# A change to a kernel

A Trainium2 kernel in raw Bass. Each change is traced through the code before it is run; then its result is given, and at the end why.

## The inputs

From the reference program:

~~~python
kernel_name = 'mk_vit_tower_d1_tok_img1024_r4_e19257'
~~~

The reference program's inputs, by name, type and shape:

~~~text
x: float32 [32, 3, 64, 64]
L0_tok_W: float32 [256, 768]
L0_tok_b: float32 [256]
L0_tok_pos_emb: float32 [16, 256]
L0_attn_W_kqv: float32 [256, 768]
L0_attn_b_kqv: float32 [768]
L0_attn_W_proj: float32 [256, 256]
L0_attn_b_proj: float32 [256]
L0_attn_slopes: float32 [16]
L0_ffn_fast_b: float32 [16, 16]
L0_ffn_w_fc: float32 [1024, 256]
L0_ffn_w_proj: float32 [256, 1024]
L0_ffn_u: float32 [1024, 16]
L0_ffn_v: float32 [16, 256]
L0_ffn_gate: float32 []
~~~

## The kernel

This version passes the check below. Parts that the changes do not touch are left out, as marked.

~~~python
from contextlib import ExitStack
import numpy as np
import concourse.bass as bass
from concourse import mybir
F32 = mybir.dt.float32
F32R = mybir.dt.float32r
BF16 = mybir.dt.bfloat16
ALU = mybir.AluOpType
ACT = mybir.ActivationFunctionType
AX = mybir.AxisListType
P = 128
IMAGES, CH, IMG, PATCH = 32, 3, 64, 16
SIDE = IMG // PATCH
S = SIDE * SIDE
TOK = IMAGES * S
FEAT = CH * PATCH * PATCH
E = 256
H, D = 16, 16
HID, RANK = 1024, 16
KF, KE, KH = FEAT // P, E // P, HID // P
HALVES = 2
HT = TOK // HALVES
BH = HT // P
BLOCKS = TOK // P
IPB = P // S
HPG = P // D
GRP = H // HPG
PAIR = 32
PAIRS_H = HT // PAIR
PPB = P // PAIR
IMG_H = HT // S
QUAD = 4
NEG_INF = -1e30
EPS = 1e-5
ROUND = 1.5 * 2.0 ** 23 + 2.0 ** 14
SCORES = GRP * IMG_H
COPIES = P // RANK
C_ID = 0
C_DUO = C_ID + P
C_QUAD = C_DUO + 2
C_REL = C_QUAD + QUAD
C_NEG = C_REL + S
C_IMG = C_NEG + S
C_SLOPE = C_IMG + 2
C_SEL = C_SLOPE + HPG
C_GATE = C_SEL + S
C_LOW = C_GATE + 1
C_QB = C_LOW + 1
C_KB = C_QB + GRP
C_VB = C_KB + GRP
C_END = C_VB + GRP
def build_program(nc, head, pos, tail, consts, w_q, w_k, w_v, w_fc, w_mlp, w_proj, proj_bias, u_t0, v_t0,
                  out):
    with ExitStack() as ctx:
        def sb(name, shape, dt=F32):
            return ctx.enter_context(nc.sbuf_tensor(name, shape, dt))
        def sem(name):
            return ctx.enter_context(nc.semaphore(name))
        psum = ctx.enter_context(nc.psum_tensor("psum", [P, 8, 512], F32))
        bank = [psum[:, i, :] for i in range(8)]
        head_sb = sb("head_sb", [P, KF, HT + E])
        tail_sb = sb("tail_sb", [P, BH, KF, P])
        pos_sb = sb("pos_sb", [S + 1, P + E])
        posb = sb("posb", [P, E])
        const_sb = sb("const_sb", [P, C_END])
        kqv_sb = sb("kqv_sb", [P, 3, KE, E])
        proj_sb = sb("proj_sb", [P, KE, E])
        proj_bias_sb = sb("proj_bias_sb", [P, E])
        fc_sb = sb("fc_sb", [P, KH, E])
        mlp_sb = sb("mlp_sb", [P, KE, HID])
        u_sb = sb("u_sb", [P, KH, RANK])
        v_sb = sb("v_sb", [RANK, E + RANK])
        vf_sb = sb("vf_sb", [P, KE, RANK])
        scale_row = sb("scale_row", [P, E])
        ident = const_sb[:, C_ID:C_ID + P]
        duo_mask = const_sb[:, C_DUO:C_DUO + 2]
        quad_mask = const_sb[:, C_QUAD:C_QUAD + QUAD]
        rel = const_sb[:, C_REL:C_REL + S]
        neg = const_sb[:, C_NEG:C_NEG + S]
        img_mask = const_sb[:, C_IMG:C_IMG + 2]
        slope = const_sb[:, C_SLOPE:C_SLOPE + HPG]
        select = const_sb[:, C_SEL:C_SEL + S]
        gate = const_sb[:, C_GATE:C_GATE + 1]
        low_rows = const_sb[:, C_LOW:C_LOW + 1]
        q_bias = const_sb[:, C_QB:C_QB + GRP]
        k_bias = const_sb[:, C_KB:C_KB + GRP]
        v_bias = const_sb[:, C_VB:C_END]
        ones = nc.const_aps.tensor(1.0, [P, 2 * HT], BF16)
        table_junk = sb("table_junk", [P, 1])
        eps_sb = sb("eps_sb", [P, 1])
        minus_two = sb("minus_two", [P, 1])
        abs_junk = sb("abs_junk", [P, HID], BF16)
        select_r = sb("select_r", [P, HPG, S], F32R)
        alibi = sb("alibi", [P, HPG, S])
        bias_t = sb("bias_t", [P, HPG, S], F32R)
        kqv_hi = sb("kqv_hi", [P, 3, KE, E], F32R)
        kqv_lo = sb("kqv_lo", [P, 3, KE, E], F32R)
        v_hi = sb("v_hi", [P, KE, COPIES * RANK], F32R)
        v_lo = sb("v_lo", [P, KE, COPIES * RANK], F32R)
        fc_sum = sb("fc_sum", [P, KH])
        mlp_sum = sb("mlp_sum", [P, KE])
# ... lines 102 to 105 left out
        mlp_whole = sb("mlp_whole", [P, KE, HID])
        fc_low, mlp_low = (w[:, :, :].rearrange("p m e -> p (m e)").bitcast(BF16).rearrange("p (w two) -> p w two", two=2)[
            :, :, 0].rearrange("p (m e) -> p m e", e=n) for w, n in ((fc_whole, E), (mlp_whole, HID)))
        fc_t = sb("fc_t", [P, KE, HID], F32R)
        mlp_t = sb("mlp_t", [P, KH, E], F32R)
        u_scaled = sb("u_scaled", [P, KH, RANK])
        u_fold = sb("u_fold", [P, KH // 4, 2, 2, 4, RANK], F32R)
        u_t = sb("u_t", [P, KH // 4, 2, P], F32R)
        h1 = sb("h1", [P, BLOCKS, E])
# ... lines 115 to 122 left out
        z2t_hi, z2t_lo = zt_hi, zt_lo
# ... lines 124 to 133 left out
        srec = sb("srec", [P, HALVES, SCORES])
        y_duo = sb("y_duo", [P, 2, GRP, BH, PPB, PAIR])
        yt = sb("yt", [P, HALVES, GRP, HT])
        low_t = sb("low_t", [P, HALVES, HT], F32R)
        RING, PART_RING = 4, 3
        relu = head_sb[:, :, :].rearrange("p k t -> p (k t)")[:, 0:PART_RING * 512].rearrange(
            "p (r a t) -> p r a t", r=PART_RING, a=2)
        sq = kqv_sb[:, :, :, :].rearrange("p w k n -> p (w k n)").rearrange("p (r a t) -> p r a t", r=PART_RING,
                                                                                  a=2)
        sq_hi = sb("sq_hi", [P, RING, 2, HT], F32R)
        sq_lo = sb("sq_lo", [P, RING, 2, HT], F32R)
        out_sb = tail_sb[:, :, :, :].rearrange("p b k t -> p (b k t)")[:, 0:BLOCKS * E].rearrange(
            "p (b e) -> p b e", b=BLOCKS)
        tok_ps = [bank[b][:, 0:E] for b in range(BLOCKS)]
        pos_ps = bank[6][:, 0:E]
        zt_ps = [bank[4], bank[5]]
        q_ps = [bank[6], bank[3]]
        k_ps = [bank[7], bank[7]]
        v_ps = [bank[0], bank[6]]
        s_ps = [psum[:, 1:3, 0:HT], psum[:, 4:6, 0:HT]]
        vf_ps = bank[3][:, 0:KE * RANK]
        row_ps = bank[3][:, E:2 * E]
        y_ps = [psum[:, 0:4, 0:HT], psum[:, 4:8, 0:HT]]
        o_ps = [bank[b][:, 0:E] for b in (4, 5, 4, 5)]
        fct_ps = psum[:, 6:8, :]
        ut_ps = bank[0]
        mlpt_ps = [psum[:, i:i + 2, :] for i in (0, 6)]
        z2t_ps = [bank[2], bank[3]]
        low_ps = [bank[2][:, 0:HT], bank[4][:, 0:HT]]
        FCB = [bank[i] for i in (0, 1, 2, 0, 5, 1, 2, 0)]
        mlp_ps = [bank[7][:, 0:E], bank[7][:, E:2 * E], bank[3][:, 0:E], bank[6][:, 0:E]]
        head_in = [sem(f"head_in{i}") for i in range(KF)]
        pos_in = sem("pos_in")
        tail_in = [sem(f"tail_in{i}") for i in range(BH)]
        const_in = sem("const_in")
        q_in, k_in, v_in = sem("q_in"), sem("k_in"), sem("v_in")
        fc_in = [sem(f"fc_in{i}") for i in range(2)]
        mlp_in = [sem(f"mlp_in{i}") for i in range(KE)]
        u_in, v0_in = sem("u_in"), sem("v0_in")
# ... lines 173 to 191 left out
        fct_ready = sem("fct_ready")
        mlpt_turned = sem("mlpt_turned")
        mlpt_ready = sem("mlpt_ready")
        vf_done, vf_copied = sem("vf_done"), sem("vf_copied")
# ... lines 196 to 214 left out
        k_copied = sem("k_copied")
# ... lines 216 to 218 left out
        v_copied = sem("v_copied")
        s_done = sem("s_done")
        max_ready = sem("max_ready")
        shift_ready = sem("shift_ready")
# ... lines 223 to 227 left out
        y_done = sem("y_done")
        duo_ready = sem("duo_ready")
        yt_ready = sem("yt_ready")
        o_done = sem("o_done")
        h2_ready = sem("h2_ready")
        bn2 = sem("bn2")
        var2 = sem("var2")
        std2 = sem("std2")
        rstd2 = sem("rstd2")
        z2_ready = sem("z2_ready")
        z2t_turned = sem("z2t_turned")
        z2t_hi_ready = sem("z2t_hi_ready")
        z2t_lo_ready = sem("z2t_lo_ready")
        low_done = sem("low_done")
        low_hi_ready = sem("low_hi_ready")
        low_ready = sem("low_ready")
        fc_done = sem("fc_done")
        relu_ready = sem("relu_ready")
        sq_ready = sem("sq_ready")
        sq_hi_ready = sem("sq_hi_ready")
        sq_lo_ready = sem("sq_lo_ready")
        mlp_step = sem("mlp_step")
        mlp_tile = sem("mlp_tile")
        out_scaled = sem("out_scaled")
        out_pool, out_dve = sem("out_pool"), sem("out_dve")
        block = ctx.enter_context(nc.Block())
        WARM_PRODUCTS = 7
        STEPS = KH // 2
        LAST = KF - 2
        Q, K, V = 0, 1, 2
        @block.sync
        def _(sp):
            for k in range(KF):
                sp.dma_start(head_sb[:, k, :], head[:, k, :]).then_inc(head_in[k], 16)
            sp.dma_start(tail_sb[:, 0, :, :], tail[:, 0, :, :]).then_inc(tail_in[0], 16)
            sp.dma_start(const_sb[:, :], consts).then_inc(const_in, 16)
            sp.dma_start(tail_sb[:, 1, :, :], tail[:, 1, :, :]).then_inc(tail_in[1], 16)
            sp.dma_start(kqv_sb[:, K, :, :], w_k).then_inc(k_in, 16)
            sp.dma_start(kqv_sb[:, Q, :, :], w_q).then_inc(q_in, 16)
# ... lines 267 to 274 left out
            sp.dma_start(u_sb[:, :, :], u_t0).then_inc(u_in, 16)
            sp.dma_start(proj_sb[:, :, :], w_proj).then_inc(proj_in, 16)
            for b in range(BLOCKS):
                if b < BH:
# ... lines 279 to 284 left out
        def _(pe):
            def embed(k, b):
                lhs = head_sb[:, k, b * P:(b + 1) * P] if b < BH else tail_sb[:, b - BH, k, :]
                return pe.matmul(tok_ps[b], lhs, head_sb[:, k, HT:HT + E], start=k == 0, stop=k == KF - 1)
            def turn(f, src, dst, ready, signal):
                for b in range(BH):
                    pe.wait_ge(ready, f * BH + b + 1)
                    for k in range(KE):
                        mm = pe.transpose(dst[:, k * HT + b * P:k * HT + (b + 1) * P],
                                          src[:, f * BH + b, k * P:(k + 1) * P], ident)
                mm.then_inc(signal, 1)
# ... lines 296 to 308 left out
            def query(f):
                qkv(f, Q, q_ps, q_w_hi, q_w_lo, q_done)
            def key(f):
                qkv(f, K, k_ps, k_w_hi, k_w_lo, k_done)
            def value(f):
                pe.wait_ge(v_w_hi, 1)
                pe.wait_ge(v_w_lo, 1)
                pe.wait_ge(zt_hi_ready, f + 1)
                pe.wait_ge(zt_lo_ready, f + 1)
                for b in range(BH):
                    t = slice(b * P, (b + 1) * P)
                    for k in range(KE):
                        hi, lo = kqv_hi[:, V, k, :], kqv_lo[:, V, k, :]
                        for i, (part, w) in enumerate(((zt_hi, hi), (zt_hi, lo), (zt_lo, hi))):
                            mm = pe.matmul(v_ps[f][:, b * E:(b + 1) * E], part[f][:, k, t], w,
                                           start=k == 0 and i == 0, stop=k == KE - 1 and i == 2)
                mm.then_inc(v_done, 1)
            def score_bias(f):
                pe.wait_ge(alibi_step, 5)
                pe.wait_ge(select_done, 1)
                for r in range(2):
                    rows = slice(r * 64, (r + 1) * 64)
                    bias = bias_t[rows, :, :].rearrange("p (o h) s -> p o (h s)", o=1)
                    pe.matmul(s_ps[f][:, r, :], select_r[rows, :, :].rearrange("p h s -> p (h s)"),
                              bias.broadcast_to([64, BH, HPG * S]), start=True, stop=False, skip_group_check=True)
            def scores(f):
                pe.wait_ge(q_copied, f + 1)
                pe.wait_ge(k_spread_act, f + 1)
                pe.wait_ge(k_spread_dve, f + 1)
                pe.wait_ge(k_spread_pool, f + 1)
                for b in range(BH):
                    for g in range(GRP):
                        c = (b * GRP + g) * QUAD * S
                        for j in range(PPB):
                            n = b * PPB + j
                            for i in range(2):
                                for r in range(2):
                                    rows = slice(r * 64, (r + 1) * 64)
                                    mm = pe.matmul(
                                        s_ps[f][j * PAIR:(j + 1) * PAIR, r, c:c + QUAD * S],
                                        q_pad[rows, f, g * PAIRS_H + n, 2 * i:2 * i + 2, :],
                                        k_spread[rows, f, g * IMG_H + 2 * n + i, :, :],
                                        start=False, stop=True, skip_group_check=True)
                mm.then_inc(s_done, 1)
            def values(f):
                pe.wait_ge(v_copied, f + 1)
                for b in range(BH):
                    pe.wait_ge(pt_ready, f * BH + b + 1)
                    for g in range(GRP):
                        for i in range(QUAD):
                            r, h = divmod(2 * i, QUAD)
                            c = (g * BH + b) * 2 * PAIR
                            e = g * P + i * PAIR
                            for j in range(PPB):
                                keys = slice(j * PAIR, (j + 1) * PAIR)
                                mm = pe.matmul(y_ps[f][i * PAIR:(i + 1) * PAIR, j, c:c + 2 * PAIR],
                                               v_sb2[keys, f, b, e:e + PAIR],
                                               prob_t[keys, f, r, b, g * QUAD + h:g * QUAD + h + 2, :],
                                               start=True, stop=True)
                mm.then_inc(y_done, 1)
            def project(f, b):
                pe.wait_ge(proj_in, 16)
                pe.wait_ge(yt_ready, f + 1)
                for g in range(GRP):
                    mm = pe.matmul(o_ps[f * BH + b], yt[:, f, g, b * P:(b + 1) * P], proj_sb[:, g, :],
                                   start=g == 0, stop=g == GRP - 1)
                mm.then_inc(o_done, 1)
            def fold_v():
                pe.wait_ge(v0_in, 16)
                for k in range(KE):
                    mm = pe.matmul(vf_ps[:, k * RANK:(k + 1) * RANK], v_sb[:, k * P:(k + 1) * P], v_sb[:, E:E + RANK],
                                   start=True, stop=True)
                mm.then_inc(vf_done, 1)
            def spread_scale():
                pe.wait_ge(mlp_scaled, 1)
                for m in range(KE):
                    mm = pe.matmul(row_ps[:, m * P:(m + 1) * P], mlp_scale[:, 0, m:m + 1].broadcast_to([P, P]), ident,
                                   start=True, stop=True)
                mm.then_inc(row_done, 1)
            def turn_u():
                pe.wait_ge(u_step, 4)
                for i in range(KH // 4):
                    for a in range(2):
                        c = (2 * i + a) * P
                        mm = pe.transpose(ut_ps[:, c:c + P],
                                          u_fold[:, i, a, :, :, :].rearrange("p q k r -> p (q k r)").bitcast(F32), ident)
                mm.then_inc(ut_turned, 1)
            def turn_fc(i):
                pe.wait_ge(ident_half, 1)
                pe.wait_ge(fc_rounded, KH // 2 * (i + 1))
                for k in range(KE):
                    for m in range(4):
                        mm = pe.matmul(fct_ps[:, k, m * P:(m + 1) * P], fc_low[:, 4 * i + m, k * P:(k + 1) * P],
                                       ident_bf[:, :], start=True, stop=True)
                mm.then_inc(fct_turned, 1)
            def turn_mlp(i):
                pe.wait_ge(mlp_rounded, KE)
                for m in range(4):
                    h = slice((4 * i + m) * P, (4 * i + m + 1) * P)
                    for o in range(KE):
                        c = (m % 2 * KE + o) * P
                        mm = pe.matmul(mlpt_ps[i][:, m // 2, c:c + P], mlp_low[:, o, h], ident_bf[:, :],
                                       start=True, stop=True)
                mm.then_inc(mlpt_turned, 1)
            def low_rank(f):
                pe.wait_ge(fold_step, 2)
                pe.wait_ge(z2t_hi_ready, f + 1)
                pe.wait_ge(z2t_lo_ready, f + 1)
                for k in range(KE):
                    for i, (w, part) in enumerate(((v_hi, z2t_hi), (v_hi, z2t_lo), (v_lo, z2t_hi))):
                        mm = pe.matmul(low_ps[f], w[:, k, :], part[f][:, k, :],
                                       start=k == 0 and i == 0, stop=k == KE - 1 and i == 2)
                mm.then_inc(low_done, 1)
            def hidden_main(f, j, parts=(z2t_hi, z2t_lo)):
                n = f * STEPS + j
                pe.wait_ge(fct_ready, j // 2 + 1)
                pe.wait_ge(z2t_hi_ready, f + 1)
                if z2t_lo in parts:
                    pe.wait_ge(z2t_lo_ready, f + 1)
                for a in range(2):
                    m = 2 * j + a
                    for k in range(KE):
                        for part in parts:
                            pe.matmul(FCB[n][:, a * HT:(a + 1) * HT], fc_t[:, k, m * P:(m + 1) * P], part[f][:, k, :],
                                      start=a == 0 and k == 0 and part is z2t_hi, stop=False, skip_group_check=True)
            def hidden_low(f, *steps):
                pe.wait_ge(ut_ready, 1)
                pe.wait_ge(low_ready, f + 1)
                for a in range(2):
                    for j in steps:
                        rows = slice(j % 2 * 64, (j % 2 + 1) * 64)
                        mm = pe.matmul(FCB[f * STEPS + j][:, a * HT:(a + 1) * HT], u_t[rows, j // 2, a, :],
                                       low_t[rows, f, :], start=False, stop=True, skip_group_check=True)
                        if a == 1:
                            mm.then_inc(fc_done, 1)
            def hidden(f, j):
                hidden_main(f, j)
                hidden_low(f, j)
            def mlp_out(f, j):
                n = f * STEPS + j
                pe.wait_ge(sq_hi_ready, n + 1)
                pe.wait_ge(sq_lo_ready, n + 1)
                last = j == STEPS - 1
                order = [(a, b) for b in range(BH) for a in range(2)] if last else \
                    [(a, b) for a in range(2) for b in range(BH)]
                for a, b in order:
                    for i, part in enumerate((sq_hi, sq_lo)):
                        mm = pe.matmul(mlp_ps[f * BH + b], part[:, n % RING, a, b * P:(b + 1) * P],
                                       mlp_t[:, 2 * j + a, :],
                                       start=j == 0 and a == 0 and i == 0 and (b == 0 or f == 1),
                                       stop=last and a == 1 and i == 1, skip_group_check=True)
                    if last and a == 1 and b == 0:
                        mm.then_inc(mlp_tile, 1)
                mm.then_inc(mlp_step, 1)
            for _ in range(WARM_PRODUCTS):
                pe.matmul(bank[7][:, 0:2 * HT], ones[:, 0:P], ones, start=True, stop=True)
            pe.wait_ge(pos_in, 16)
            pe.matmul(pos_ps, pos_sb[:, 0:P], pos_sb[:, P:P + E], start=True, stop=True).then_inc(pos_done, 1)
            for k in range(LAST):
                pe.wait_ge(head_in[k], 16)
                for b in range(BH):
                    embed(k, b)
            for b in range(BH):
                for k in range(LAST, KF):
                    pe.wait_ge(head_in[k], 16)
                    mm = embed(k, b)
                mm.then_inc(tok_done, 1)
            pe.wait_ge(tail_in[0], 16)
# ... lines 477 to 487 left out
            turn(1, z, zt_ps[1], z1_ready, zt_turned)
            value(0)
            score_bias(0)
            scores(0)
            pe.wait_ge(k_copied, 1)
            key(1)
            query(1)
            pe.wait_ge(shift_ready, 1)
            pe.wait_ge(v_copied, 1)
            turn_u()
            score_bias(1)
            scores(1)
            value(1)
            pe.wait_ge(ut_ready, 1)
            pe.wait_ge(q_copied, 2)
            values(0)
            pe.wait_ge(v_copied, 2)
            pe.wait_ge(k_copied, 2)
            turn_fc(0)
            pe.wait_ge(duo_ready, 3)
            fold_v()
            pe.wait_ge(shift_ready, 2)
            project(0, 0)
            project(0, 1)
            turn_mlp(0)
            pe.wait_ge(fct_ready, 1)
            turn_fc(1)
            turn(0, z, z2t_ps[0], z2_ready, z2t_turned)
            pe.wait_ge(vf_copied, 1)
            spread_scale()
            pe.wait_ge(mlpt_ready, 1)
            hidden_main(0, 0, (z2t_hi,))
            hidden_main(0, 1, (z2t_hi,))
            low_rank(0)
            hidden_main(0, 0, (z2t_lo,))
            hidden_main(0, 1, (z2t_lo,))
            pe.wait_ge(fct_ready, 2)
            values(1)
            hidden_low(0, 0, 1)
            hidden(0, 2)
            pe.wait_ge(relu_ready, 2)
            hidden(0, 3)
            pe.wait_ge(duo_ready, 6)
            turn_mlp(1)
            project(1, 0)
            project(1, 1)
            pe.wait_ge(mlpt_ready, 2)
            mlp_out(0, 0)
            pe.wait_ge(row_copied, 1)
            turn(1, z, z2t_ps[1], z2_ready, z2t_turned)
            mlp_out(0, 1)
            hidden_main(1, 0, (z2t_hi,))
            hidden_main(1, 1, (z2t_hi,))
            low_rank(1)
            hidden_main(1, 0, (z2t_lo,))
            hidden_main(1, 1, (z2t_lo,))
            hidden_low(1, 0, 1)
            pe.wait_ge(relu_ready, 6)
            hidden(1, 2)
            mlp_out(0, 2)
            pe.wait_ge(relu_ready, 8)
            hidden(1, 3)
            mlp_out(0, 3)
            mlp_out(1, 0)
            mlp_out(1, 1)
            mlp_out(1, 2)
            mlp_out(1, 3)
        @block.scalar
        def _(act):
            act.dma_start(pos_sb[:, :], pos).then_inc(pos_in, 16)
            act.wait_ge(eps_set, 1)
            nc.scalar.activation(table_junk[:, :], eps_sb[:, :], ACT.Sqrt)
            def norm_std(b, which, var_ready, std_ready):
                act.wait_ge(var_ready, b + 1)
                nc.scalar.activation(std[:, which, b:b + 1], mv[:, which, b, 1:2], ACT.Sqrt,
                                     bias=eps_sb[:, 0:1]).then_inc(std_ready, 1)
            def weight_high(which, arrived, ready):
                act.wait_ge(arrived, 16)
                nc.scalar.activation(kqv_hi[:, which, :, :], kqv_sb[:, which, :, :], ACT.Copy).then_inc(ready, 1)
            def copy_out(dst, src, turned, count, ready):
                act.wait_ge(turned, count)
                nc.scalar.activation(dst, src, ACT.Copy).then_inc(ready, 1)
            def mlp_sums(o):
                act.wait_ge(mlp_in[o], 16)
                if o > 0:
                    act.wait_ge(mlp_summed, o)
                nc.scalar.activation(abs_junk[:, :], mlp_sb[:, o, :], ACT.Abs,
                                     accum_out=mlp_sum[:, o:o + 1]).then_inc(mlp_summed, 1)
            def fc_signs(i):
                act.wait_ge(two_set, 1)
                act.wait_ge(fct_turned, i + 1)
                nc.scalar.activation(fc_t[:, :, i * 512:(i + 1) * 512], fct_ps, ACT.Sign,
                                     bias=minus_two[:, 0:1]).then_inc(fct_ready, 1)
            def mlp_signs(i):
                act.wait_ge(mlpt_turned, i + 1)
                nc.scalar.activation(mlp_t[:, 4 * i:4 * i + 4, :].rearrange("p (a b) e -> p a (b e)", a=2), mlpt_ps[i],
                                     ACT.Sign, bias=minus_two[:, 0:1]).then_inc(mlpt_ready, 1)
            def query_copy(f):
                act.wait_ge(const_in, 16)
                act.wait_ge(q_zero, 1)
                act.wait_ge(q_done, f + 1)
                for g in range(GRP):
                    src = q_ps[f][:, g * HT:(g + 1) * HT].rearrange("p (n i s) -> p n i s", i=2, s=S)
                    last = nc.scalar.activation(q_pad[:, f, g * PAIRS_H:(g + 1) * PAIRS_H, 0:4:3, :], src,
                                                ACT.Identity, bias=q_bias[:, g:g + 1])
                last.then_inc(q_copied, 1)
            def key_copy(f):
                act.wait_ge(k_done, f + 1)
                for g in range(GRP):
                    last = nc.scalar.activation(k_sb[:, f, g, :], k_ps[f][:, g * HT:(g + 1) * HT],
                                                ACT.Identity, bias=k_bias[:, g:g + 1])
                last.then_inc(k_copied, 1)
            def key_spread(f, heads):
                act.wait_ge(k_copied, f + 1)
                src = k_sb[:, f, :, :].rearrange("p g (n s) -> p (g n) s", s=S)
                for h in heads:
                    last = nc.scalar.activation(k_spread[:, f, :, h, :], src, ACT.Copy, scale=quad_mask[:, h:h + 1])
                last.then_inc(k_spread_act, 1)
            def exponentials(f):
                act.wait_ge(shift_ready, f + 1)
                nc.scalar.activation(prob[:, f, :, :], shifted[:, f, :, :], ACT.Exp,
                                     scale=float(D) ** -0.5).then_inc(prob_ready, 1)
            def value_copy(f):
                act.wait_ge(v_done, f + 1)
                nc.scalar.activation(v_sb2[:, f, :, :], v_ps[f].rearrange("p (b e) -> p b e", b=BH),
                                     ACT.Copy).then_inc(v_copied, 1)
            def duo_rows(f):
                act.wait_ge(y_done, f + 1)
                if f > 0:
                    act.wait_ge(yt_ready, f)
                src = y_ps[f].rearrange("p j (g b h q) -> p g j b h q", g=GRP, h=2, q=PAIR)
                dst = y_duo[:, :, :, :, :, :].rearrange("p h g b j q -> p h g j b q")
                for g in range(GRP):
                    nc.scalar.activation(dst[:, 0, g], src[:, g, :, :, 0, :], ACT.Identity, scale=duo_mask[:, 0:1],
                                         bias=v_bias[:, g:g + 1]).then_inc(duo_ready, 1)
                src = y_ps[f].rearrange("p j (c h q) -> p j c h q", h=2, q=PAIR)
                dst = y_duo[:, 1, :, :, :, :].rearrange("p g b j q -> p j (g b) q")
                nc.scalar.activation(dst, src[:, :, :, 1, :], ACT.Copy, scale=duo_mask[:, 1:2]).then_inc(duo_ready, 1)
            copy_out(posb[:, :], pos_ps, pos_done, 1, posb_ready)
            norm_std(0, 0, var1, std1)
            norm_std(1, 0, var1, std1)
            weight_high(K, k_in, k_w_hi)
            weight_high(Q, q_in, q_w_hi)
            copy_out(zt_hi[0][:, :, :], zt_ps[0][:, :], zt_turned, 1, zt_hi_ready)
            norm_std(2, 0, var1, std1)
            weight_high(V, v_in, v_w_hi)
            norm_std(3, 0, var1, std1)
            key_spread(0, (0,))
            query_copy(0)
            copy_out(zt_hi[1][:, :, :], zt_ps[1][:, :], zt_turned, 2, zt_hi_ready)
            value_copy(0)
            nc.scalar.activation(table_junk[:, :], eps_sb[:, :], ACT.Exp)
            mlp_sums(0)
            key_copy(1)
            exponentials(0)
            key_spread(1, (0,))
            query_copy(1)
            copy_out(u_t[:, :, :, :].rearrange("p i a m -> p (i a m)"), ut_ps, ut_turned, 1, ut_ready)
            mlp_sums(1)
            value_copy(1)
            exponentials(1)
            duo_rows(0)
            nc.scalar.activation(table_junk[:, :], eps_sb[:, :], ACT.Sqrt)
            fc_signs(0)
            norm_std(0, 1, var2, std2)
            mlp_signs(0)
            norm_std(1, 1, var2, std2)
            copy_out(vf_sb[:, :, :], vf_ps.rearrange("p (k r) -> p k r", r=RANK), vf_done, 1, vf_copied)
            copy_out(z2t_hi[0][:, :, :], z2t_ps[0][:, :], z2t_turned, 1, z2t_hi_ready)
            fc_signs(1)
            copy_out(scale_row[:, :], row_ps, row_done, 1, row_copied)
            def low_high(f):
                act.wait_ge(low_done, f + 1)
                nc.scalar.activation(low_t[:, f, :], low_ps[f], ACT.Copy).then_inc(low_hi_ready, 1)
            def relus(n):
                j, free = n % STEPS, n - PART_RING
                if free >= 0:
                    act.wait_ge(sq_ready, free + 1)
                    act.wait_ge(sq_hi_ready, free + 1)
                act.wait_ge(fc_done, n + 1)
                for a in range(2):
                    m = 2 * j + a
                    nc.scalar.activation(relu[:, n % PART_RING, a, :], FCB[n][:, a * HT:(a + 1) * HT],
                                         ACT.Relu, scale=fc_scale[:, 0, m:m + 1]).then_inc(relu_ready, 1)
            def squares(n):
                if n >= RING:
                    act.wait_ge(mlp_step, n - RING + 1)
                act.wait_ge(relu_ready, 2 * n + 2)
                nc.scalar.activation(sq_hi[:, n % RING, :, :], relu[:, n % PART_RING, :, :],
                                     ACT.Square).then_inc(sq_hi_ready, 1)
            low_high(0)
            duo_rows(1)
            relus(0)
            squares(0)
            mlp_signs(1)
            relus(1)
            squares(1)
            norm_std(2, 1, var2, std2)
            norm_std(3, 1, var2, std2)
            relus(2)
            squares(2)
            copy_out(z2t_hi[1][:, :, :], z2t_ps[1][:, :], z2t_turned, 2, z2t_hi_ready)
            relus(3)
            squares(3)
            low_high(1)
            relus(STEPS)
            for n in range(STEPS, HALVES * STEPS):
                if n + 1 < HALVES * STEPS:
                    relus(n + 1)
                squares(n)
        @block.vector
        def _(dve):
            dve.memset(eps_sb[:, :], EPS).then_inc(eps_set, 1)
            dve.memset(minus_two[:, :], -2.0).then_inc(two_set, 1)
            def fc_sums(i):
                tiles = slice(i * KH // 2, (i + 1) * KH // 2)
                dve.wait_ge(fc_in[i], 16)
                dve.tensor_reduce(fc_sum[:, tiles], fc_sb[:, tiles, :], AX.X, ALU.add,
                                  apply_absolute_value=True).then_inc(fc_summed, 1)
            def scales(sums, scale, n, length, summed, scaled):
                dve.wait_ge(summed, n)
                dve.tensor_scalar(scale[:, 0, :], sums[:, :], 1.0 / length, EPS, ALU.mult,
                                  ALU.max).then_inc(scaled, 1)
                dve.wait_ge(scaled, 1)
                dve.reciprocal(scale[:, 1, :], scale[:, 0, :]).then_inc(scaled, 1)
            def stats(b, which, hidden_state, src, other, src_done, h_sem, bn_sem, var_sem):
                dve.wait_ge(src_done, b + 1)
                dve.tensor_tensor(hidden_state[:, b, :], src, other, ALU.add).then_inc(h_sem, 1)
                dve.wait_ge(h_sem, b + 1)
                dve.bn_stats(bn6[:, which, b, :], hidden_state[:, b, :]).then_inc(bn_sem, 1)
                dve.wait_ge(bn_sem, b + 1)
                dve.bn_aggr(mv[:, which, b, :], bn6[:, which, b, :]).then_inc(var_sem, 1)
            def normalise(b, which, hidden_state, std_sem, rstd_sem, z_sem):
                dve.wait_ge(std_sem, b + 1)
                dve.reciprocal(rstd[:, which, b:b + 1], std[:, which, b:b + 1]).then_inc(rstd_sem, 1)
                dve.wait_ge(rstd_sem, b + 1)
                dve.tensor_scalar(z[:, b, :], hidden_state[:, b, :], mv[:, which, b, 0:1], rstd[:, which, b:b + 1],
                                  ALU.subtract, ALU.mult).then_inc(z_sem, 1)
            def stats1(b):
                stats(b, 0, h1, tok_ps[b], posb[:, :], tok_done, h1_ready, bn1, var1)
            def normalise1(b):
                normalise(b, 0, h1, std1, rstd1, z1_ready)
            def stats2(b):
                dve.wait_ge(residual_ready, b // BH + 1)
                stats(b, 1, h2, o_ps[b], h1[:, b, :], o_done, h2_ready, bn2, var2)
            def normalise2(b):
                normalise(b, 1, h2, std2, rstd2, z2_ready)
            def low_part(dst, src, hi, count, hi_ready, signal):
                dve.wait_ge(hi_ready, count)
                dve.tensor_tensor(dst, src, hi.bitcast(F32), ALU.subtract).then_inc(signal, 1)
            def zt_low(f):
                low_part(zt_lo[f][:, :, :], zt_ps[f][:, :].rearrange("p (k t) -> p k t", k=KE), zt_hi[f][:, :, :],
                         f + 1, zt_hi_ready, zt_lo_ready)
            def z2t_low(f):
                low_part(z2t_lo[f][:, :, :], z2t_ps[f][:, :].rearrange("p (k t) -> p k t", k=KE),
                         z2t_hi[f][:, :, :], f + 1, z2t_hi_ready, z2t_lo_ready)
            def key_copy(f):
                dve.wait_ge(k_done, f + 1)
                dve.tensor_tensor(k_sb[:, f, :, :], k_ps[f].rearrange("p (g t) -> p g t", g=GRP),
                                  k_bias.rearrange("p (g o) -> p g o", o=1).broadcast_to([P, GRP, HT]),
                                  ALU.add).then_inc(k_copied, 1)
            def key_spread(f, heads):
                dve.wait_ge(k_copied, f + 1)
                src = k_sb[:, f, :, :].rearrange("p g (n s) -> p (g n) s", s=S)
                for h in heads:
                    last = dve.tensor_scalar(k_spread[:, f, :, h, :], src, quad_mask[:, h:h + 1], None, ALU.mult)
                last.then_inc(k_spread_dve, 1)
            def per_row(t, f):
                return t[:, f, :].rearrange("p (n o) -> p n o", o=1).broadcast_to([P, SCORES, S])
            def softmax_shift(f):
                dve.wait_ge(s_done, f + 1)
                rows_ = s_ps[f].rearrange("p r (n s) -> p r n s", s=S)
                max_ = smax[:, f, :].rearrange("p (r n o) -> p r n o", r=2, o=1)
                dve.tensor_reduce(max_[:, :, :, 0], rows_, AX.X, ALU.max).then_inc(max_ready, 1)
                dve.wait_ge(max_ready, f + 1)
                dve.tensor_tensor(shifted[:, f, :, :].rearrange("p (r n) s -> p r n s", r=2), rows_,
                                  max_.broadcast_to([P, 2, SCORES // 2, S]), ALU.subtract).then_inc(shift_ready, 1)
            def softmax_sum(f):
                dve.wait_ge(prob_ready, f + 1)
                dve.tensor_reduce(ssum[:, f, :], prob[:, f, :, :], AX.X, ALU.add).then_inc(sum_ready, 1)
                dve.wait_ge(sum_ready, f + 1)
                dve.reciprocal(srec[:, f, :], ssum[:, f, :]).then_inc(recip_ready, 1)
            def softmax_divide(f, i):
                dve.wait_ge(recip_ready, f + 1)
                if f > 0:
                    dve.wait_ge(pt_ready, BH * f)
                dve.scalar_tensor_tensor(prob_n[:, :, i, :], prob[:, f, :, :], img_mask[:, i:i + 1],
                                         per_row(srec, f), ALU.mult, ALU.mult).then_inc(norm_ready, 1)
            def softmax_turn(f):
                dve.wait_ge(norm_ready, 2 * f + 2)
                src = prob_n[:, :, :, :].rearrange("p (r b h) i s -> p r b h (i s)", r=2, b=BH)
                for b in range(BH):
                    dve.transpose(prob_t[:, f, :, b, :, :], src[:, :, b, :, :]).then_inc(pt_ready, 1)
            def rows_sum(f):
                dve.wait_ge(duo_ready, 3 * f + 3)
                even, odd = (y_duo[:, h, :, :, :, :].rearrange("p g b j q -> p (g b j q)") for h in range(2))
                dve.tensor_tensor(yt[:, f, :, :].rearrange("p g t -> p (g t)"), even, odd,
                                  ALU.add).then_inc(yt_ready, 1)
            def low_rank_factors():
                dve.wait_ge(u_in, 16)
                dve.wait_ge(fc_scaled, 2)
                recip = fc_scale[:, 1, :].rearrange("p (m o) -> p m o", o=1).broadcast_to([P, KH, RANK])
                dve.scalar_tensor_tensor(u_scaled[:, :, :], u_sb[:, :, :], gate, recip,
                                         ALU.mult, ALU.mult).then_inc(u_step, 1)
            def low_low(f):
                dve.wait_ge(low_hi_ready, f + 1)
                dve.scalar_tensor_tensor(low_t[:, f, :], low_t[:, f, :].bitcast(F32), low_rows, low_ps[f],
                                         ALU.mult, ALU.add).then_inc(low_ready, 1)
            def scale_result(b):
                if b < BH:
                    dve.wait_ge(mlp_step, STEPS)
                elif b == BH:
                    dve.wait_ge(mlp_tile, 2)
                else:
                    dve.wait_ge(mlp_step, 2 * STEPS)
                dve.wait_ge(row_copied, 1)
                dve.tensor_tensor(out_sb[:, b, :], mlp_ps[b], scale_row[:, :], ALU.mult).then_inc(out_scaled, 1)
            def add_result(b):
                dve.wait_ge(out_scaled, b + 1)
                dve.tensor_tensor(out_sb[:, b, :], out_sb[:, b, :], h2[:, b, :], ALU.add).then_inc(out_dve, 1)
            def square(n):
                r, old = n % PART_RING, n - PART_RING
                dve.wait_ge(relu_ready, 2 * n + 2)
                if old >= 0:
                    dve.wait_ge(sq_lo_ready, old + 1)
                dve.tensor_tensor(sq[:, r, :, :], relu[:, r, :, :], relu[:, r, :, :], ALU.mult).then_inc(sq_ready, 1)
            def square_low(n):
                if n >= RING:
                    dve.wait_ge(mlp_step, n - RING + 1)
                dve.wait_ge(sq_ready, n + 1)
                low_part(sq_lo[:, n % RING, :, :], sq[:, n % PART_RING, :, :], sq_hi[:, n % RING, :, :], n + 1,
                         sq_hi_ready, sq_lo_ready)
# ... lines 820 to 833 left out
            fc_sums(1)
            scales(fc_sum, fc_scale, 2, E, fc_summed, fc_scaled)
            low_rank_factors()
            softmax_shift(0)
            key_spread(1, (3,))
            softmax_sum(0)
            softmax_divide(0, 0)
            softmax_divide(0, 1)
            softmax_turn(0)
            softmax_shift(1)
            scales(mlp_sum, mlp_scale, KE, HID, mlp_summed, mlp_scaled)
            softmax_sum(1)
            rows_sum(0)
            softmax_divide(1, 0)
            stats2(0)
            stats2(1)
            normalise2(0)
            normalise2(1)
            softmax_divide(1, 1)
            z2t_low(0)
            softmax_turn(1)
            low_low(0)
            rows_sum(1)
            square(0)
            square_low(0)
            stats2(2)
            stats2(3)
            square(1)
            normalise2(2)
            normalise2(3)
            square_low(1)
            square(2)
            z2t_low(1)
            square_low(2)
            square(3)
            square_low(3)
            low_low(1)
            square(STEPS)
            for n in range(STEPS, HALVES * STEPS):
                if n + 1 < HALVES * STEPS:
                    square(n + 1)
                square_low(n)
            scale_result(0)
            scale_result(1)
            for b in (2, 3):
                scale_result(b)
                add_result(b)
        @block.gpsimd
        def _(pool):
            pool.memset(q_pad[:, :, :, :, :], 0.0).then_inc(q_zero, 1)
            def bias_tables():
                pool.wait_ge(const_in, 16)
                rel_, neg_, select_ = (t.rearrange("p (o s) -> p o s", o=1).broadcast_to([P, HPG, S])
                                       for t in (rel, neg, select))
                pool.tensor_scalar(ident_bf[:, :], ident, 1.0, 1.0, ALU.mult, ALU.mult).then_inc(ident_half, 1)
                pool.tensor_scalar(select_r[:, :, :], select_, 1.0, 1.0, ALU.mult, ALU.mult).then_inc(select_done, 1)
                pool.tensor_tensor(alibi[:, :, :], rel_, slope.rearrange("p (h o) -> p h o", o=1).broadcast_to(
                    [P, HPG, S]), ALU.mult).then_inc(alibi_step, 1)
                pool.wait_ge(alibi_step, 1)
                pool.tensor_tensor(alibi[:, :, :], alibi[:, :, :], neg_, ALU.add).then_inc(alibi_step, 1)
            def bias_parts():
                pool.wait_ge(alibi_step, 2)
                pool.tensor_scalar(bias_t[:, :, :], alibi[:, :, :], 1.0, 1.0, ALU.mult, ALU.mult).then_inc(alibi_step, 1)
                pool.wait_ge(alibi_step, 3)
                for r in range(2):
                    low = slice(r * 64 + 32, (r + 1) * 64)
                    pool.tensor_tensor(bias_t[low, :, :], alibi[low, :, :], bias_t[low, :, :].bitcast(F32),
                                       ALU.subtract).then_inc(alibi_step, 1)
                pool.wait_ge(alibi_step, 5)
            def weight_low(which, hi_ready, signal):
                pool.wait_ge(hi_ready, 1)
                pool.tensor_tensor(kqv_lo[:, which, :, :], kqv_sb[:, which, :, :],
                                   kqv_hi[:, which, :, :].bitcast(F32), ALU.subtract).then_inc(signal, 1)
# ... lines 907 to 911 left out
            def residual(f):
                pool.wait_ge(proj_bias_in, 16)
                pool.wait_ge(z1_ready, BH * (f + 1))
                rows_ = h1[:, f * BH:(f + 1) * BH, :]
                pool.tensor_tensor(rows_, rows_, proj_bias_sb[:, :].rearrange("p (o e) -> p o e", o=1).broadcast_to(
                    [P, BH, E]), ALU.add).then_inc(residual_ready, 1)
            def key_spread(f, heads):
                pool.wait_ge(k_copied, f + 1)
                src = k_sb[:, f, :, :].rearrange("p g (n s) -> p (g n) s", s=S)
                for h in heads:
                    last = pool.tensor_scalar(k_spread[:, f, :, h, :], src, quad_mask[:, h:h + 1], 1.0,
                                              ALU.mult, ALU.mult)
                last.then_inc(k_spread_pool, 1)
            def rounds(w, scale, dst, tiles, scaled, signal):
                pool.wait_ge(scaled, 2)
                for m in tiles:
                    pool.tensor_scalar(dst[:, m, :], w[:, m, :], scale[:, 1, m:m + 1], ROUND, ALU.mult,
                                       ALU.add).then_inc(signal, 1)
            def value_factors():
                pool.wait_ge(vf_copied, 1)
                factors = vf_sb[:, :, :].rearrange("p k (o r) -> p k o r", o=1).broadcast_to([P, KE, COPIES, RANK])
                hi, lo = (t[:, :, :].rearrange("p k (c r) -> p k c r", r=RANK) for t in (v_hi, v_lo))
                pool.tensor_scalar(hi, factors, 1.0, 1.0, ALU.mult, ALU.mult).then_inc(fold_step, 1)
                pool.wait_ge(fold_step, 1)
                pool.tensor_tensor(lo, factors, hi.bitcast(F32), ALU.subtract).then_inc(fold_step, 1)
# ... lines 937 to 951 left out
            def add_result(b):
                pool.wait_ge(out_scaled, b + 1)
                pool.tensor_tensor(out_sb[:, b, :], out_sb[:, b, :], h2[:, b, :], ALU.add).then_inc(out_pool, 1)
# ... lines 955 to 979 left out
def kernel(x, L0_tok_W, L0_tok_b, L0_tok_pos_emb, L0_attn_W_kqv, L0_attn_b_kqv, L0_attn_W_proj,
# ... lines 981 to 985 left out
    def by_partition(w):
        return w.reshape(-1, P, w.shape[-1]).transpose(1, 0, 2)
# ... lines 988 to 997 left out
    arrays = {
        "head": np.concatenate([x_t[:, :, 0:HT], by_partition(a(L0_tok_W).T)], axis=2),
        "pos": np.concatenate([np.concatenate([np.tile(np.eye(S, dtype=np.float32), (1, IPB)), np.ones((1, P), np.float32)]),
# ... lines 1001 to 1013 left out
    args = {n: nc.dram_tensor(n, t.shape, mybir.dt.from_np(t.dtype), kind="ExternalInput").ap()
            for n, t in arrays.items()}
    out = nc.dram_tensor("out", (TOK, E), F32, kind="ExternalOutput").ap()
# ... lines 1017 to 1020 left out
~~~

## The check

Each version is built for the chip and then run in the instruction-level simulator with its race detector on. The run must end, and the outputs must be finite and agree with the reference within bounds. A version can fail by a data race, a semaphore race, a deadlock, NaN or inf, wrong values, a read of memory that it has not written, or a refusal by the build. The simulator fills memory that was never written with NaN and refuses most reads of bytes that still belong to an earlier tile. The race detector takes semaphore waits and drains, with what follows from them, as order. Queue order serves between TensorE's matmuls and transposes, except in the row-tile case below; on another engine it does not order a compute instruction's write after an earlier compute instruction's read, whatever the distance. It also counts as data races, when nothing orders them, two engines on one PSUM bank and 32-partition quadrant, reads included; two matmuls from different row tiles of one tiling mode into one bank and quadrant; and two Pool instructions in which different Q7 cores both read or both write the same 16 partitions, the cores being counted from each operand's start partition. A wait on an engine's compute instruction covers its earlier compute instructions. Most reads of SBUF or PSUM bytes last written under another tensor's name are refused, padding included.

## Change 1, to the kernel above

~~~diff
--- before.py
+++ after.py
@@ -85,7 +85,7 @@
         q_bias = const_sb[:, C_QB:C_QB + GRP]
         k_bias = const_sb[:, C_KB:C_KB + GRP]
         v_bias = const_sb[:, C_VB:C_END]
-        ones = nc.const_aps.tensor(1.0, [P, 2 * HT], BF16)
+        ones = nc.const_aps.tensor(1.0, [P, P], BF16)
         table_junk = sb("table_junk", [P, 1])
         eps_sb = sb("eps_sb", [P, 1])
         minus_two = sb("minus_two", [P, 1])
@@ -154,10 +154,10 @@
         vf_ps = bank[3][:, 0:KE * RANK]
         row_ps = bank[3][:, E:2 * E]
         y_ps = [psum[:, 0:4, 0:HT], psum[:, 4:8, 0:HT]]
-        o_ps = [bank[b][:, 0:E] for b in (4, 5, 4, 5)]
-        fct_ps = psum[:, 6:8, :]
+        o_ps = [bank[b][:, 0:E] for b in (0, 1, 4, 5)]
+        fct_ps = [psum[:, i:i + 2, :] for i in (6, 4)]
         ut_ps = bank[0]
-        mlpt_ps = [psum[:, i:i + 2, :] for i in (0, 6)]
+        mlpt_ps = [psum[:, i:i + 2, :] for i in (2, 6)]
         z2t_ps = [bank[2], bank[3]]
         low_ps = [bank[2][:, 0:HT], bank[4][:, 0:HT]]
         FCB = [bank[i] for i in (0, 1, 2, 0, 5, 1, 2, 0)]
@@ -251,7 +251,7 @@
         out_scaled = sem("out_scaled")
         out_pool, out_dve = sem("out_pool"), sem("out_dve")
         block = ctx.enter_context(nc.Block())
-        WARM_PRODUCTS = 7
+        WARM_PRODUCTS = 24
         STEPS = KH // 2
         LAST = KF - 2
         Q, K, V = 0, 1, 2
@@ -366,13 +366,14 @@
                                                prob_t[keys, f, r, b, g * QUAD + h:g * QUAD + h + 2, :],
                                                start=True, stop=True)
                 mm.then_inc(y_done, 1)
-            def project(f, b):
+            def project(f):
                 pe.wait_ge(proj_in, 16)
                 pe.wait_ge(yt_ready, f + 1)
-                for g in range(GRP):
-                    mm = pe.matmul(o_ps[f * BH + b], yt[:, f, g, b * P:(b + 1) * P], proj_sb[:, g, :],
-                                   start=g == 0, stop=g == GRP - 1)
-                mm.then_inc(o_done, 1)
+                for b in range(BH):
+                    for g in range(GRP):
+                        mm = pe.matmul(o_ps[f * BH + b], yt[:, f, g, b * P:(b + 1) * P], proj_sb[:, g, :],
+                                       start=g == 0, stop=g == GRP - 1)
+                    mm.then_inc(o_done, 1)
             def fold_v():
                 pe.wait_ge(v0_in, 16)
                 for k in range(KE):
@@ -398,7 +399,7 @@
                 pe.wait_ge(fc_rounded, KH // 2 * (i + 1))
                 for k in range(KE):
                     for m in range(4):
-                        mm = pe.matmul(fct_ps[:, k, m * P:(m + 1) * P], fc_low[:, 4 * i + m, k * P:(k + 1) * P],
+                        mm = pe.matmul(fct_ps[i][:, k, m * P:(m + 1) * P], fc_low[:, 4 * i + m, k * P:(k + 1) * P],
                                        ident_bf[:, :], start=True, stop=True)
                 mm.then_inc(fct_turned, 1)
             def turn_mlp(i):
@@ -461,7 +462,7 @@
                         mm.then_inc(mlp_tile, 1)
                 mm.then_inc(mlp_step, 1)
             for _ in range(WARM_PRODUCTS):
-                pe.matmul(bank[7][:, 0:2 * HT], ones[:, 0:P], ones, start=True, stop=True)
+                pe.matmul(bank[7][:, 0:P], ones, ones, start=True, stop=True)
             pe.wait_ge(pos_in, 16)
             pe.matmul(pos_ps, pos_sb[:, 0:P], pos_sb[:, P:P + E], start=True, stop=True).then_inc(pos_done, 1)
             for k in range(LAST):
@@ -504,44 +505,41 @@
             pe.wait_ge(v_copied, 2)
             pe.wait_ge(k_copied, 2)
             turn_fc(0)
+            pe.wait_ge(shift_ready, 2)
+            turn_fc(1)
             pe.wait_ge(duo_ready, 3)
             fold_v()
-            pe.wait_ge(shift_ready, 2)
-            project(0, 0)
-            project(0, 1)
+            project(0)
+            pe.wait_ge(vf_copied, 1)
             turn_mlp(0)
-            pe.wait_ge(fct_ready, 1)
-            turn_fc(1)
+            pe.wait_ge(fct_ready, 2)
+            values(1)
+            pe.wait_ge(mlpt_ready, 1)
             turn(0, z, z2t_ps[0], z2_ready, z2t_turned)
-            pe.wait_ge(vf_copied, 1)
             spread_scale()
-            pe.wait_ge(mlpt_ready, 1)
+            pe.wait_ge(duo_ready, 6)
+            turn_mlp(1)
             hidden_main(0, 0, (z2t_hi,))
             hidden_main(0, 1, (z2t_hi,))
             low_rank(0)
             hidden_main(0, 0, (z2t_lo,))
             hidden_main(0, 1, (z2t_lo,))
-            pe.wait_ge(fct_ready, 2)
-            values(1)
+            project(1)
             hidden_low(0, 0, 1)
             hidden(0, 2)
             pe.wait_ge(relu_ready, 2)
-            hidden(0, 3)
-            pe.wait_ge(duo_ready, 6)
-            turn_mlp(1)
-            project(1, 0)
-            project(1, 1)
-            pe.wait_ge(mlpt_ready, 2)
-            mlp_out(0, 0)
+            hidden_main(0, 3)
             pe.wait_ge(row_copied, 1)
             turn(1, z, z2t_ps[1], z2_ready, z2t_turned)
+            hidden_low(0, 3)
+            pe.wait_ge(mlpt_ready, 2)
+            hidden_main(1, 0, (z2t_hi,))
+            low_rank(1)
+            mlp_out(0, 0)
+            hidden_main(1, 0, (z2t_lo,))
+            hidden_main(1, 1)
+            hidden_low(1, 0, 1)
             mlp_out(0, 1)
-            hidden_main(1, 0, (z2t_hi,))
-            hidden_main(1, 1, (z2t_hi,))
-            low_rank(1)
-            hidden_main(1, 0, (z2t_lo,))
-            hidden_main(1, 1, (z2t_lo,))
-            hidden_low(1, 0, 1)
             pe.wait_ge(relu_ready, 6)
             hidden(1, 2)
             mlp_out(0, 2)
@@ -576,7 +574,7 @@
             def fc_signs(i):
                 act.wait_ge(two_set, 1)
                 act.wait_ge(fct_turned, i + 1)
-                nc.scalar.activation(fc_t[:, :, i * 512:(i + 1) * 512], fct_ps, ACT.Sign,
+                nc.scalar.activation(fc_t[:, :, i * 512:(i + 1) * 512], fct_ps[i], ACT.Sign,
                                      bias=minus_two[:, 0:1]).then_inc(fct_ready, 1)
             def mlp_signs(i):
                 act.wait_ge(mlpt_turned, i + 1)
@@ -647,14 +645,16 @@
             value_copy(1)
             exponentials(1)
             duo_rows(0)
+            fc_signs(0)
+            copy_out(vf_sb[:, :, :], vf_ps.rearrange("p (k r) -> p k r", r=RANK), vf_done, 1, vf_copied)
+            fc_signs(1)
             nc.scalar.activation(table_junk[:, :], eps_sb[:, :], ACT.Sqrt)
-            fc_signs(0)
             norm_std(0, 1, var2, std2)
             mlp_signs(0)
             norm_std(1, 1, var2, std2)
-            copy_out(vf_sb[:, :, :], vf_ps.rearrange("p (k r) -> p k r", r=RANK), vf_done, 1, vf_copied)
+            duo_rows(1)
             copy_out(z2t_hi[0][:, :, :], z2t_ps[0][:, :], z2t_turned, 1, z2t_hi_ready)
-            fc_signs(1)
+            mlp_signs(1)
             copy_out(scale_row[:, :], row_ps, row_done, 1, row_copied)
             def low_high(f):
                 act.wait_ge(low_done, f + 1)
@@ -676,20 +676,18 @@
                 nc.scalar.activation(sq_hi[:, n % RING, :, :], relu[:, n % PART_RING, :, :],
                                      ACT.Square).then_inc(sq_hi_ready, 1)
             low_high(0)
-            duo_rows(1)
+            norm_std(2, 1, var2, std2)
             relus(0)
+            norm_std(3, 1, var2, std2)
             squares(0)
-            mlp_signs(1)
             relus(1)
+            copy_out(z2t_hi[1][:, :, :], z2t_ps[1][:, :], z2t_turned, 2, z2t_hi_ready)
             squares(1)
-            norm_std(2, 1, var2, std2)
-            norm_std(3, 1, var2, std2)
             relus(2)
             squares(2)
-            copy_out(z2t_hi[1][:, :, :], z2t_ps[1][:, :], z2t_turned, 2, z2t_hi_ready)
+            low_high(1)
             relus(3)
             squares(3)
-            low_high(1)
             relus(STEPS)
             for n in range(STEPS, HALVES * STEPS):
                 if n + 1 < HALVES * STEPS:
@@ -843,31 +841,31 @@
             softmax_shift(1)
             scales(mlp_sum, mlp_scale, KE, HID, mlp_summed, mlp_scaled)
             softmax_sum(1)
+            softmax_divide(1, 0)
             rows_sum(0)
-            softmax_divide(1, 0)
+            softmax_divide(1, 1)
+            softmax_turn(1)
             stats2(0)
             stats2(1)
             normalise2(0)
             normalise2(1)
-            softmax_divide(1, 1)
             z2t_low(0)
-            softmax_turn(1)
+            rows_sum(1)
             low_low(0)
-            rows_sum(1)
+            stats2(2)
+            stats2(3)
+            normalise2(2)
+            normalise2(3)
             square(0)
             square_low(0)
-            stats2(2)
-            stats2(3)
+            z2t_low(1)
             square(1)
-            normalise2(2)
-            normalise2(3)
             square_low(1)
+            low_low(1)
             square(2)
-            z2t_low(1)
             square_low(2)
             square(3)
             square_low(3)
-            low_low(1)
             square(STEPS)
             for n in range(STEPS, HALVES * STEPS):
                 if n + 1 < HALVES * STEPS:
~~~

### Trace

1. The diff in order.
 - `ones` shrinks to [P, P].
 - `o_ps` moves to banks 0, 1, 4, 5. `fct_ps` becomes a pair, banks 6-7 and 4-5. `mlpt_ps[0]` moves to banks 2-3.
 - WARM_PRODUCTS goes from 7 to 24, each product writing `bank[7][:, 0:P]`.
 - `project(f)` loops over b. `turn_fc` and `fc_signs` index `fct_ps[i]`.
 - PE order: `turn_fc(1)`, `values(1)`, `turn_mlp(1)`, `project(1)`, `turn(1, ...)` and the second half's `hidden_main` calls move, with waits moved.
 - ACT order: `fc_signs(1)`, `duo_rows(1)`, `mlp_signs(1)`, `norm_std(2/3)`, the second `z2t_hi` copy and `low_high(1)` move.
 - DVE order: both divides and `softmax_turn(1)` go ahead of `stats2(0)`; `rows_sum(1)`, `stats2(2/3)`, `z2t_low(1)` and `low_low(1)` move.

2. Warm products: [128,128] BF16 stationary and moving operands with 128 fp32 output columns fit one bank. Each has `start=True`, and bank 7 has no earlier reader. Lines 477-487 are left out and could name `ones`; the printed lines use it only here.

3. `turn_fc(0)` writes banks 6-7. Last readers there are `value_copy(1)` (bank 6) and ACT `key_copy(1)` (bank 7); `pe.wait_ge(v_copied, 2)` and `pe.wait_ge(k_copied, 2)` cover both.

4. `turn_fc(1)` now writes banks 4-5. Can `softmax_shift(1)` still be reading `s_ps[1]` there? Its subtraction raises `shift_ready` to 2, and `pe.wait_ge(shift_ready, 2)` now stands directly before. ACT may be in `duo_rows(0)`, but on banks 0-3. No overlap.

5. Does `turn_fc(1)` ahead of `fold_v` make a cycle? It waits for `fc_rounded` 8, raised by Pool `rounds`, which needs `fc_scaled` 2 from DVE before `softmax_shift(0)`. Pool's `value_factors` waits for `vf_copied`, which now follows `turn_fc(1)`. If Pool placed it before the last fc rounds, there would be a cycle; Pool's call order is in the left-out lines 955 to 979. The old ACT queue put `mlp_signs(0)` before the vf copy, so the mlp rounds precede `value_factors` in a passing program. The fc half is not fixed by printed lines. This stays an unseen-line risk, not a finding.

6. `fold_v` writes bank 3 columns 0-31 after `pe.wait_ge(duo_ready, 3)`, so `duo_rows(0)` has read banks 0-3. `project(0)` writes banks 0 and 1 under the same wait plus `yt_ready` 1. `turn_mlp(0)` writes banks 2-3 after `vf_copied` 1, the only later reader of bank 3. Clean.

7. `values(1)` writes banks 4-7 with row tile j in bank 4+j. Readers `fc_signs(0)` and `fc_signs(1)` are covered by `fct_ready` 2. It needs `pt_ready` 4, and DVE reaches `softmax_turn(1)` waiting only on `recip_ready`, its own `pt_ready` 2, `norm_ready` 4 and, in `rows_sum(0)`, `duo_ready` 3, which `values(0)` has fed. The queue therefore advances.

8. ACT up to there: `fc_signs(0)`, vf copy, `fc_signs(1)`, `norm_std(0)` needing `var2` 1. That needs `o_done` 1 from `project(0)`, which needs `yt_ready` 1 from `rows_sum(0)`, ahead of `stats2(0)`. `mlp_signs(0)` then meets `mlpt_turned` 1, and `duo_rows(1)` meets `y_done` 2 and `yt_ready` 1. No cycle.

9. `turn(0, z, z2t_ps[0], ...)` writes bank 2 after `mlpt_ready` 1 and `z2_ready` 2. `spread_scale` writes bank 3 columns 256-511, also behind `mlpt_ready` 1. `turn_mlp(1)` writes banks 6-7 after `duo_ready` 6, so `y_ps[1]` has been read.

10. `hidden_main(0, 0)` and `(0, 1)` write banks 0 and 1, now holding `o_ps[0]` and `o_ps[1]`. Has DVE read them? `stats2(0)` and `stats2(1)` precede `normalise2(1)`, which raises `z2_ready` to 2, awaited in `turn(0)`. A wait on an engine's compute instruction covers its earlier compute instructions, so yes.

11. `low_rank(0)` starts in bank 2 after `z2t_hi_ready` 1 and `z2t_lo_ready` 1, both readers of that bank. The Trainium skill's PSUM page says a `first_mm` clears bits over the whole bank in the written quadrants. The partial sums open then are in banks 0 and 1, untouched. In bank 0, a=0 starts and a=1 finds cleared bits, so it overwrites and the lo parts add.

12. `project(1)` writes banks 4-5 after `yt_ready` 2. `rows_sum(1)` precedes `low_low(0)` on DVE and needs `duo_ready` 6, met. `stats2(2)` then needs `low_hi_ready` 1 (through `low_low(0)`) and `o_done` 3. ACT `low_high(0)` needs `low_done` 1, ahead of `project(1)` on PE. Order holds.

13. `hidden(0, 2)` writes bank 2 after `low_ready` 1, hence after `low_high(0)` and `low_low(0)`. `hidden_main(0, 3)` writes bank 0 after `relu_ready` 2. Row tiles: j=0 uses rows 0-63 in bank 0 and j=3 rows 64-127 in the same bank, separated by that wait; j=1 uses bank 1, j=2 bank 2.

14. `turn(1)` between `hidden_main(0, 3)` and `hidden_low(0, 3)` writes bank 3, after `row_copied` 1. Its `z2_ready` 4 needs `norm_std(3)`, after `relus(0)`, which needs only `fc_done` 1. DVE reaches `normalise2(3)` before `square(0)`. No deadlock.

15. Second half. `hidden_main(1, 0)` writes bank 5 and `low_rank(1)` bank 4; `stats2(2/3)` are covered by `z2_ready` 4. `z2t_lo_ready` 2 needs `square_low(0)`, hence `sq_hi_ready` 1 from `squares(0)`, which precedes the second `z2t_hi` copy on ACT. Met.

16. `hidden_main(1, 1)` writes bank 1, now before `mlp_out(0, 1)`, so the old cover through `sq_hi_ready` 2 is gone. Can `relus(1)` still be reading bank 1? On ACT `relus(1)` now stands before `copy_out(z2t_hi[1]...)`, which raises `z2t_hi_ready` to 2; PE waited for f + 1 = 2. Covered.

17. `mlp_out(0, 0)` writes bank 7 after `mlpt_ready` 2. Its start is only at b=0, so the b=1 half overwrites on cleared bits.

18. `hidden_low(1, 0, 1)` needs `low_ready` 2. DVE passes `square_low(1)` with `sq_hi_ready` 2; `low_low(1)` needs ACT `low_high(1)`, after `relus(2)` (`fc_done` 3, already issued) and `squares(2)`. None waits on later PE work.

19. Rings: `relus(3)` reuses slot 0 after `sq_ready` 1 and `sq_hi_ready` 1; `square(3)` after `sq_lo_ready` 1; `squares(4)` after `mlp_step` 1. `hidden(1, 2)` takes bank 2 after `relu_ready` 6, `hidden(1, 3)` bank 0 after 8. Last trip: `relus(7)` waits for `sq_ready` 5 and `sq_hi_ready` 5, met by `square(4)` and `squares(4)`.

20. Shared buffers: `duo_rows(1)` overwrites `y_duo` after `yt_ready` 1. `z2t_hi` over `zt_hi` follows `z2t_turned`, after all PE readers. Semaphore incrementers and their sequences are unchanged.

21. Weighing: no printed line fails. The riskiest new access is `hidden_main(1, 1)` on bank 1, closed by `z2t_hi_ready` 2 following `relus(1)`. The residual doubt is Pool's unseen order around `fc_rounded` 8. The forecast is a pass.

Verdict before the run: it passes the check (chance of passing: 87 in 100).

### Result

The version passed the check. It also gave the right result on a Trainium2 chip.

## Why change 1 passed

A near version failed with a data race:

~~~text
PsumBankConflict: PSUM bank conflict (core 0): PE WRITE(psum) and the earlier Activation READ(psum) both use PSUM bank 7, partitions 0-31, and nothing orders them: the earlier instruction is Activation instruction #49 and engine PE is only synchronized with Activation instructions through #44.
Prior Instruction I-927 : ACT Activation out=[dt.float32@y_duo_set+256:[[1024, 128], [32, 4], [128, 2], [1, 32]]] in=[dt.float32@psum_set+2176:[[4096, 128], [512, 4], [64, 2], [1, 32]], dt.float32@const_sb_set+199:[[200, 128], [1, 1]], dt.float32@const_sb_set+128:[[200, 128], [1, 1]], 0] func=ActivationFunctionType.Identity  update:S[duo_ready]++1
[cut]
~~~

From that version to this one (the hunks that bear on the fault; 8 others are left out):

~~~diff
--- before.py
+++ after.py
@@ -498,23 +499,25 @@
             score_bias(1)
             scores(1)
-            pe.wait_ge(k_copied, 2)
-            turn_fc(0)
+            value(1)
             pe.wait_ge(ut_ready, 1)
             pe.wait_ge(q_copied, 2)
             values(0)
+            pe.wait_ge(v_copied, 2)
+            pe.wait_ge(k_copied, 2)
+            turn_fc(0)
             pe.wait_ge(shift_ready, 2)
-            value(1)
+            turn_fc(1)
             pe.wait_ge(duo_ready, 3)
             fold_v()
-            project(0, 0)
-            pe.wait_ge(v_copied, 2)
-            project(0, 1)
+            project(0)
+            pe.wait_ge(vf_copied, 1)
             turn_mlp(0)
-            pe.wait_ge(fct_ready, 1)
-            turn_fc(1)
+            pe.wait_ge(fct_ready, 2)
+            values(1)
+            pe.wait_ge(mlpt_ready, 1)
             turn(0, z, z2t_ps[0], z2_ready, z2t_turned)
-            pe.wait_ge(vf_copied, 1)
             spread_scale()
-            pe.wait_ge(mlpt_ready, 1)
+            pe.wait_ge(duo_ready, 6)
+            turn_mlp(1)
             hidden_main(0, 0, (z2t_hi,))
             hidden_main(0, 1, (z2t_hi,))
@@ -522,29 +525,23 @@
             hidden_main(0, 0, (z2t_lo,))
             hidden_main(0, 1, (z2t_lo,))
+            project(1)
             hidden_low(0, 0, 1)
-            pe.wait_ge(fct_ready, 2)
-            hidden_main(0, 2)
-            values(1)
-            hidden_low(0, 2)
+            hidden(0, 2)
             pe.wait_ge(relu_ready, 2)
-            hidden(0, 3)
-            mlp_out(0, 0)
-            pe.wait_ge(duo_ready, 6)
-            turn_mlp(1)
-            project(1, 0)
-            project(1, 1)
-            mlp_out(0, 1)
+            hidden_main(0, 3)
             pe.wait_ge(row_copied, 1)
             turn(1, z, z2t_ps[1], z2_ready, z2t_turned)
+            hidden_low(0, 3)
             pe.wait_ge(mlpt_ready, 2)
-            mlp_out(0, 2)
             hidden_main(1, 0, (z2t_hi,))
-            hidden_main(1, 1, (z2t_hi,))
             low_rank(1)
+            mlp_out(0, 0)
             hidden_main(1, 0, (z2t_lo,))
-            hidden_main(1, 1, (z2t_lo,))
+            hidden_main(1, 1)
             hidden_low(1, 0, 1)
+            mlp_out(0, 1)
             pe.wait_ge(relu_ready, 6)
             hidden(1, 2)
+            mlp_out(0, 2)
             pe.wait_ge(relu_ready, 8)
             hidden(1, 3)
@@ -646,15 +643,17 @@
             copy_out(u_t[:, :, :, :].rearrange("p i a m -> p (i a m)"), ut_ps, ut_turned, 1, ut_ready)
             mlp_sums(1)
+            value_copy(1)
             exponentials(1)
             duo_rows(0)
-            value_copy(1)
+            fc_signs(0)
+            copy_out(vf_sb[:, :, :], vf_ps.rearrange("p (k r) -> p k r", r=RANK), vf_done, 1, vf_copied)
+            fc_signs(1)
             nc.scalar.activation(table_junk[:, :], eps_sb[:, :], ACT.Sqrt)
-            fc_signs(0)
             norm_std(0, 1, var2, std2)
             mlp_signs(0)
             norm_std(1, 1, var2, std2)
-            copy_out(vf_sb[:, :, :], vf_ps.rearrange("p (k r) -> p k r", r=RANK), vf_done, 1, vf_copied)
+            duo_rows(1)
             copy_out(z2t_hi[0][:, :, :], z2t_ps[0][:, :], z2t_turned, 1, z2t_hi_ready)
-            fc_signs(1)
+            mlp_signs(1)
             copy_out(scale_row[:, :], row_ps, row_done, 1, row_copied)
             def low_high(f):
@@ -678,18 +677,16 @@
                                      ACT.Square).then_inc(sq_hi_ready, 1)
             low_high(0)
+            norm_std(2, 1, var2, std2)
             relus(0)
+            norm_std(3, 1, var2, std2)
             squares(0)
             relus(1)
+            copy_out(z2t_hi[1][:, :, :], z2t_ps[1][:, :], z2t_turned, 2, z2t_hi_ready)
             squares(1)
-            duo_rows(1)
             relus(2)
             squares(2)
-            mlp_signs(1)
-            norm_std(2, 1, var2, std2)
-            norm_std(3, 1, var2, std2)
+            low_high(1)
             relus(3)
             squares(3)
-            copy_out(z2t_hi[1][:, :, :], z2t_ps[1][:, :], z2t_turned, 2, z2t_hi_ready)
-            low_high(1)
             relus(STEPS)
             for n in range(STEPS, HALVES * STEPS):
~~~

The easiest place to break is PSUM banks 4-7. `values(1)` fills them, and ACT reads them in `duo_rows(1)` before PE may reuse them.

The near version's message shows this failure. The prior instruction writes `y_duo` from `psum_set+2176`, and 2176 = 4·512 + 128, which is the g = 1 read of `y_ps[1]` in `duo_rows(1)`. The cut message does not name the PE write. It is likely `mlp_out(0, 0)`, which writes `mlp_ps[0]` in bank 7. There it followed `hidden(0, 3)` and stood before `pe.wait_ge(duo_ready, 6)`. Its own wait for `sq_hi_ready` 1 reached only `squares(0)`, while ACT ran `duo_rows(1)` after `squares(1)`.

In this version `pe.wait_ge(duo_ready, 6)` stands before `turn_mlp(1)`, the first PE write to banks 6-7 after `values(1)`, and `mlp_out(0, 0)` comes later. `duo_rows(1)` now stands ahead of the first `z2t_hi` copy, so that wait can be met early. `project(1)` in banks 4-5 follows the same wait and `yt_ready` 2.

The deciding rule, two engines on one bank and quadrant with nothing ordering them, comes from the message. The PSUM page of the Trainium skill states it for the chip too. The near version on a chip: not run.

The trace in hindsight. The forecast was right. Step 9 decided it: `turn_mlp(1)` follows `duo_ready` 6, so ACT has read `y_ps[1]`. Step 17 cites only `mlpt_ready` 2 for bank 7, which also suffices, since `mlp_signs(1)` follows `duo_rows(1)` on ACT.

Step 7 is false in "waiting only on `recip_ready`, its own `pt_ready` 2, `norm_ready` 4". That list holds from `softmax_divide(1, 0)` on. Earlier in the DVE queue stand `s_done` 2, `mlp_summed` 2 and `prob_ready` 2, among others, and they do not change its conclusion.

Step 5 rested on left-out lines, the Pool order of the fc rounds against `value_factors`; the pass settles that no cycle arises there.

To carry over. When a reordering moves matmuls into PSUM banks that another engine evacuates, check that the wait for the last evacuating read stands before the first PE write to those banks, and that a wait on that engine's earlier work is not taken for it.
